# A change to a kernel

A Trainium2 kernel in raw Bass. Each change is traced through the code before it is run; then its result is given, and at the end why.

## The inputs

From the reference program:

~~~python
kernel_name = 'mk_adaln_d1_jaxref_r8_dc5eee'
_drawn_inputs = setup_inputs
def setup_inputs(seed: int=0):
    np.random.seed(seed)
    _w = jnp.asarray
    def _L0_attn_setup():
        import jax, jax.numpy as jnp
        import numpy as np
        B, S, H_DIM = (2, 256, 256)
        N_HEADS, D_HEAD = (16, 128)
        key = jax.random.key(seed)
        k1, k2, k3 = jax.random.split(key, 3)
        x = jax.random.normal(k1, (B, S, H_DIM), dtype=jnp.float32)
        w_qkv = jax.random.normal(k2, (H_DIM, 3 * N_HEADS * D_HEAD), dtype=jnp.float32) * 0.02
        w_o = jax.random.normal(k3, (N_HEADS * D_HEAD, H_DIM), dtype=jnp.float32) * 0.02
        return {'x': x, 'w_qkv': w_qkv, 'w_o': w_o}
    _L0_attn_in = _L0_attn_setup()
    def _L0_ffn_setup():
        import jax, jax.numpy as jnp
        import numpy as np
        B, L, D = (2, 128, 256)
        E, K = (8, 2)
        H, HS = (176, 352)
        key = jax.random.key(seed)
        ks = jax.random.split(key, 9)
        s = 0.02
        return {'x': jax.random.normal(ks[0], (B, L, D), dtype=jnp.float32), 'gate_w': jax.random.normal(ks[1], (E, D), dtype=jnp.float32) * s, 'w_gate': jax.random.normal(ks[2], (E, D, H), dtype=jnp.float32) * s, 'w_up': jax.random.normal(ks[3], (E, D, H), dtype=jnp.float32) * s, 'w_down': jax.random.normal(ks[4], (E, H, D), dtype=jnp.float32) * s, 'shgate_w': jax.random.normal(ks[5], (D,), dtype=jnp.float32) * s, 'shw_gate': jax.random.normal(ks[6], (D, HS), dtype=jnp.float32) * s, 'shw_up': jax.random.normal(ks[7], (D, HS), dtype=jnp.float32) * s, 'shw_down': jax.random.normal(ks[8], (HS, D), dtype=jnp.float32) * s}
    _L0_ffn_in = _L0_ffn_setup()
    _L0_c = _w((lambda *s: np.random.randn(*s).astype(np.float32) * 0.05)(8, 256))
    _L0_wmod = _w((lambda *s: np.random.randn(*s).astype(np.float32) * 0.05)(256, 6 * 256) * 256 ** (-0.5))
    _d = {'L0_attn_x': _L0_attn_in['x'], 'L0_attn_w_qkv': _L0_attn_in['w_qkv'], 'L0_attn_w_o': _L0_attn_in['w_o'], 'L0_ffn_gate_w': _L0_ffn_in['gate_w'], 'L0_ffn_w_gate': _L0_ffn_in['w_gate'], 'L0_ffn_w_up': _L0_ffn_in['w_up'], 'L0_ffn_w_down': _L0_ffn_in['w_down'], 'L0_ffn_shgate_w': _L0_ffn_in['shgate_w'], 'L0_ffn_shw_gate': _L0_ffn_in['shw_gate'], 'L0_ffn_shw_up': _L0_ffn_in['shw_up'], 'L0_ffn_shw_down': _L0_ffn_in['shw_down'], 'L0_c': _L0_c, 'L0_wmod': _L0_wmod}
    _x0 = _d['L0_attn_x']
    _d['L0_attn_x'] = jax.random.normal(jax.random.fold_in(jax.random.key(seed), 1), (8, 256, 256), dtype=_x0.dtype)
    del _x0
    return _d
def setup_inputs(seed=0):
    import zlib
    import numpy as np
    out = dict(_drawn_inputs(seed))
    spreads = {}
    factors = {'L0_ffn_gate_w': 8.0,
     'L0_ffn_w_gate': 8.0,
     'L0_ffn_w_up': 8.0,
     'L0_ffn_w_down': 8.0,
     'L0_ffn_shgate_w': 8.0,
     'L0_ffn_shw_gate': 8.0,
     'L0_ffn_shw_up': 8.0,
     'L0_ffn_shw_down': 8.0}
    for name, (base, spread) in spreads.items():
        noise = np.random.default_rng([zlib.crc32(name.encode()), seed]).standard_normal(out[name].shape)
        drawn = base * np.exp(spread * noise) if base else spread * noise
        out[name] = jnp.asarray(drawn.astype(out[name].dtype))
    for name, factor in factors.items():
        out[name] = (out[name] * factor).astype(out[name].dtype)
    return out
~~~

## The kernel

This version passes the check below. Parts that the changes do not touch are left out, as marked.

~~~python
from contextlib import ExitStack
import concourse.bass as bass
from concourse import mybir
P = 128
ALU = mybir.AluOpType
ACT = mybir.ActivationFunctionType
F32 = mybir.dt.float32
I32 = mybir.dt.int32
F32R = mybir.dt.float32r
AX_X = mybir.AxisListType.X
LN_EPS = 1e-5
NEWTON = 3
LN_LINKS = 5 + 3 * NEWTON
GATE_MIN = 0.25
SA, CA, GA, SB, CB, GB = range(6)
def adaln_block(nc, x, w_qkv, w_o, gate_w, w_gate, w_up, w_down, shgate_w, shw_gate, shw_up,
                shw_down, cond, wmod, ident_in, spread_in, order_in, out):
    B, S, D = x.shape
    HD = w_o.shape[0]
    DH = P
    NH = HD // DH
    DC = D // P
    TT = S // P
    E, _, H = w_gate.shape
    HS = shw_gate.shape[1]
    NF = E * H + HS
    FT = -(-NF // P)
    FE = E * H // P
    NT = 512
    TILES = B * S // NT
    TPT = NT // P
    BPT = NT // S
    SCALE = float(DH) ** -0.5
    G = E + 1
    GP = G + G % 2
    UNITS = B * NH
    SLOTS = 4
# ... lines 38 to 40 left out
    with ctx:
        keep, early, late = ctx.enter_context(ExitStack()), ExitStack(), ExitStack()
        top = {}
        def sb(where, name, shape, dt=F32):
            n = 4
            for s in shape[1:]:
                n *= s
            start[name] = top.get(id(where), 0)
            top[id(where)] = start[name] + n
            return where.enter_context(nc.sbuf_tensor(name, shape, dt))
        start = {}
        def skip_to(where, name):
            n = start[name] - top.get(id(where), 0)
            assert n >= 0, name
            if n:
                sb(where, f"gap{len(start)}_before_{name}", [P, n // 4])
        def sem(name):
            return ctx.enter_context(nc.semaphore(name))
        ident = sb(keep, "ident", [P, P])
# ... lines 60 to 75 left out
        h_hi = sb(early, "h_hi", [P, DC, 2 * S], F32R)
# ... lines 77 to 103 left out
        cTs = x1[:, DC * 6 + 1, 0:DC * B].rearrange("p (c b) -> p c b", c=DC)
        mtmp = x1[:, DC * 6 + 2, 0:2 * DC * B].rearrange("p (a c b) -> p a c b", a=2, c=DC)
        assert DC * 6 + 3 <= B * TT
        raws = ExitStack()
        graw = sb(raws, "graw", [P, DC, NF])
        uraw = sb(raws, "uraw", [P, DC, NF])
        draw = sb(raws, "draw", [P, FT, D])
        skip_to(raws, "qk_hi")
        spread_raw = sb(raws, "spread_raw", [2 * G, FT * P])
        raws.close()
        HEAD_BYTES = 3 * D * 4
        graw_heads, uraw_heads = (-(-start[n] // HEAD_BYTES) for n in ("uraw", "draw"))
        draw_heads = -(-(start["draw"] + FT * D * 4) // HEAD_BYTES)
        g_lo = sb(late, "g_lo", [P, DC, NF], F32R)
        u_lo = sb(late, "u_lo", [P, DC, NF], F32R)
        d_lo = sb(late, "d_lo", [P, FT, D], F32R)
        fs = sb(late, "fs", [P, NT])
        fu = sb(late, "fu", [P, 2, NT])
        skip_to(late, "wq_lo")
        g_hi = sb(late, "g_hi", [P, DC, NF], F32R)
        u_hi = sb(late, "u_hi", [P, DC, NF], F32R)
        d_hi = sb(late, "d_hi", [P, FT, D], F32R)
        rest_small = sb(late, "rest_small", [P, (start["wo_hi"] - top[id(late)]) // 4])
        skip_to(late, "wo_hi")
        h2_hi = sb(late, "h2_hi", [P, DC, B * S - NT], F32R)
        h2_lo = sb(late, "h2_lo", [P, DC, B * S - NT], F32R)
        skip_to(late, "qk_hi")
        spread = sb(late, "spread", [2 * G, FT * P], F32R)
        skip_to(late, "h_hi")
        combT = sb(late, "combT", [2 * G, B * S], F32R)
        skip_to(late, "h_next")
        late_small = sb(late, "late_small", [P, 1024])
        small_r = sb(late, "small_r", [P, 2 * DC * GP + B * TT * G], F32R)
        skip_to(late, "probs")
        f_hi = sb(late, "f_hi", [P, 2, NT], F32R)
        f_lo = sb(late, "f_lo", [P, 2, NT], F32R)
        assert top[id(late)] <= start["psum_hi"]
        gw_hi, gw_lo = (small_r[:, k * DC * GP:(k + 1) * DC * GP].rearrange("p (c g) -> p c g", c=DC)
                        for k in range(2))
        all_r = small_r[:, 2 * DC * GP:].rearrange("p (t e) -> p t e", t=B * TT)
        comb_r = [all_r[:, 0:TPT, :], all_r[:, TPT:, :]]
        y2T = h2
        x2 = xn2
        late.close()
        late.close()
        gw_sb = late_small[0:G, 0:D]
# ... lines 150 to 153 left out
        class Experts:
            def __init__(self, place, first, n, comb_r):
                off = [first]
                def small(*sizes):
                    a = off[0]
                    m = n
                    for s in sizes:
                        m *= s
                    off[0] += m
                    assert off[0] <= place.shape[1]
                    ap = place[:, a:a + m]
                    return ap.rearrange("p (t e) -> p t e", t=n) if sizes else ap
                self.n = n
                self.exps, self.probs, self.masked = small(G), small(E), small(E)
                self.sel1, self.sel2 = small(E), small(E)
                self.comb, self.comb2 = small(G), small(2 * G)
                self.m1, self.m2, self.rank, self.total = (small() for _ in range(4))
                self.comb_r = comb_r
        experts = [Experts(late_small, D + DC * GP + E, TPT, comb_r[0]),
                   Experts(rest_small, 0, B * TT - TPT, comb_r[1])]
        bank = [ctx.enter_context(nc.psum_tensor(f"bank{i}", [P, 512], F32)) for i in range(8)]
        qk_ps = [bank[i][:].rearrange("p (a s) -> p a s", a=2) for i in (0, 1)]
        s_ps = [bank[i][:].rearrange("p (t s) -> p t s", t=TT) for i in (2, 3)]
        v_ps = [bank[i][:].rearrange("p (a s) -> p a s", a=2) for i in (4, 5)]
        acc = bank[6][:].rearrange("p (c s) -> p c s", c=DC)
        tr = bank[7][:].rearrange("p (c s) -> p c s", c=2)
        cst_in = sem("cst_in")
        wmod_in = [sem(f"wmod_in{i}") for i in range(2)]
        c_tr = sem("c_tr")
        c_copied = sem("c_copied")
# ... lines 184 to 231 left out
        d_hi_done = sem("d_hi_done")
        d_lo_done = sem("d_lo_done")
        ln2_chain = sem("ln2_chain")
        xn2_done = sem("xn2_done")
        xn2_tr = sem("xn2_tr")
        h2_done = sem("h2_done")
        half2_chain = sem("half2_chain")
        h2_hi_done = sem("h2_hi_done")
        h2_lo_done = sem("h2_lo_done")
        lg_made = sem("lg_made")
        gate_chain = sem("gate_chain")
        gate_sub = sem("gate_sub")
        gate_exp = sem("gate_exp")
        comb_done = sem("comb_done")
        comb_tr = sem("comb_tr")
        combT_done = sem("combT_done")
        g_made = sem("g_made")
        u_made = sem("u_made")
        c_made = sem("c_made")
# ... lines 251 to 260 left out
        def f32(ap):
            return ap.bitcast(F32)
# ... lines 263 to 266 left out
        MODS = 6 * DC
        LAG = dict(scores=1, smax=1, exp=2, qsum_p=3, v=4, qsum=5, vals=5, split=6, wo=7)
        STEP_Y = LAG["wo"]
        STEP_YT, STEP_X1, STEP_XT, STEP_HN = STEP_Y + 2, STEP_Y + 3, STEP_Y + 4, STEP_Y + 5
        MOD_STEP = 5
        STEP_LN, STEP_LN2 = 8, 11
        def turn(b, h, lag, stage):
            bb, g = (b, h - lag) if h >= lag else (b - 1, h - lag + NH)
            if not isinstance(b, int) or (0 <= bb < B):
                stage(bb, g, bb * NH + g)
        def wait(eng, s, value):
            if not isinstance(value, int) or value > 0:
                eng.wait_ge(s, value)
        ROWS_STEP, PARTS_STEP, LOGITS_STEP, FFN_STEP = 0, 1, 2, 3
        LAST_YT, LAST_X1 = STEP_Y, STEP_Y + 1
        ROWS_AT = {2: 1, 4: 2, 7: 3}
        NORM_AT = {j: [(g, n) for n in range(a, z)] for j, g, a, z in (
            (0, 1, 0, 9), (1, 1, 9, LN_LINKS + 1), (2, 2, 0, 9), (3, 2, 9, LN_LINKS + 1),
            (5, 3, 0, 9), (6, 3, 9, LN_LINKS + 1))}
        CHOICE_AT = 10
        assert FFN_STEP + min(ROWS_AT) + 3 >= LAST_X1
        assert len(ROWS_AT) == TILES - 1 and max(ROWS_AT) + 3 <= CHOICE_AT
        def at(j, stage, after=0):
            if j - after in ROWS_AT:
                stage(ROWS_AT[j - after])
        def rows_parts(t):
            if isinstance(t, int) and t == 0:
                return h2_hi0, h2_lo0
            q = bass.ds(t * NT - NT, NT)
            return h2_hi[:, :, q], h2_lo[:, :, q]
        comb_banks = ((7,), (7, 5, 6))
        rows_banks = ((0, 1), (5, 7), (5, 6), (5, 6))
        block = ctx.enter_context(nc.Block())
        @block.sync
        def _(sp):
            sp.dma_start(ident[:], ident_in).then_inc(cst_in, 16)
            sp.dma_start(c_sb, cond).then_inc(cst_in, 16)
            wmod_v = wmod.rearrange("(c p) n -> p c n", p=P)
            sp.dma_start(x_ln[:], x_v[0]).then_inc(x_in, 16)
            sp.dma_start(wmod_sb[:, :, 0:2 * D], wmod_v[:, :, 0:2 * D]).then_inc(wmod_in[0], 16)
            def head_weights(h):
                if h >= SLOTS:
                    sp.wait_ge(w_lo_done, h - SLOTS + 1)
                    sp.wait_ge(wo_lo_done, h - SLOTS + 1)
                slot = wraw[:, h % SLOTS, :]
                dst = slot[:, 0:3 * D].rearrange("p (a c d) -> p a c d", a=3, c=DC)
                for a in range(3):
                    sp.dma_start(dst[:, a], wqkv_v[h][:, a]).then_inc(w_in[h % SLOTS], 16)
                sp.dma_start(slot[:, 3 * D:4 * D], wo_v[h]).then_inc(w_in[h % SLOTS], 16)
# ... lines 316 to 334 left out
            def feature_weights(raw, w, shw):
                for c in range(DC):
                    sp.dma_start(raw[:, c, 0:E * H].rearrange("p (e h) -> p e h", e=E),
                                 w[:, c * P:(c + 1) * P, :].rearrange("e p h -> p e h")).then_inc(fw_in, 16)
                sp.dma_start(raw[:, :, E * H:NF], shw.rearrange("(c p) h -> p c h", p=P)).then_inc(fw_in, 16)
# ... lines 340 to 356 left out
            with sp.Fori(0, TILES) as t:
                sp.wait_ge(x2_done, t + 1)
                sp.dma_start(out_v[:, bass.ds(t * TPT, TPT), :], x2[:]).then_inc(out_done, 16)
            sp.wait_ge(out_done, 16 * TILES)
        @block.tensor
        def _(pe):
            def three(dst, lhs, rhs, start, stop, skip=False):
                n = len(lhs)
                for k in range(n):
                    for m, (i, j) in enumerate(((0, 0), (1, 0), (0, 1))):
                        mm = nc.tensor.matmul(dst, lhs[k][i], rhs[k][j], start=start and k == 0 and m == 0,
                                              stop=stop and k == n - 1 and m == 2, skip_group_check=skip)
                return mm
            pe.wait_ge(cst_in, 32)
            for c in range(DC):
                mm = nc.tensor.transpose(bank[0][:, c * B:(c + 1) * B], c_sb[:, c * P:(c + 1) * P], ident[0:B, 0:B])
            mm.then_inc(c_tr, 1)
            pe.wait_ge(c_silu, 1)
            def modulations(part, ps, chunks):
                pe.wait_ge(wmod_in[part], 16)
                if part:
                    pe.wait_ge(hn_done, 1)
                for m in chunks:
                    for c in range(DC):
                        mm = nc.tensor.matmul(ps[:, m * B:(m + 1) * B], wmod_sb[:, c, m * P:(m + 1) * P],
                                              cTs[:, c, :], start=c == 0, stop=c == DC - 1)
                mm.then_inc(mod_made, 1)
            modulations(0, bank[1], range(2 * DC))
            def x_transposes(b):
                pe.wait_ge(xn_done, b + 1)
                if not isinstance(b, int) or b >= 2:
                    pe.wait_ge(x1_done, b - 1)
                elif b == 1:
                    pe.wait_ge(mod_ready, 1)
                for c in range(DC):
                    for t in range(TT):
                        mm = nc.tensor.transpose(tr[:, c, t * P:(t + 1) * P], xn[:, t, c * P:(c + 1) * P], ident[:])
                mm.then_inc(xn_tr, 1)
            def y_transposes(b):
                pe.wait_ge(y_done, b + 1)
                pe.wait_ge(hn_done, b + 2)
                if isinstance(b, int) and b == B - 1:
                    pe.wait_ge(h2_done, 2)
                for t in range(TT):
                    for c in range(DC):
                        mm = nc.tensor.transpose(tr[:, t, c * P:(c + 1) * P], yT[:, c, t * P:(t + 1) * P], ident[:])
                mm.then_inc(y_tr, 1)
            def queries_keys(b, g, u):
                if isinstance(b, int) and b == 0:
                    pe.wait_ge(w_lo_done, g + 1)
                if g == 0:
                    pe.wait_ge(h_lo_done, b + 1)
                wait(pe, qk_lo_done, u - 1)
                for a in range(2):
                    mm = three(qk_ps[g % 2][:, a, :],
                               [(wq_hi[:, g, a, c, :], wq_lo[:, g, a, c, :]) for c in range(DC)],
                               act_rows(b), True, True)
                mm.then_inc(qk_made, 1)
            def act_rows(b):
                q = bass.ds((b % 2) * S, S)
                return [(h_hi[:, c, q], h_lo[:, c, q]) for c in range(DC)]
            def scores(b, g, u):
                r = g % 2
                pe.wait_ge(qk_lo_done, u + 1)
                wait(pe, exp_done, u - 1)
                for t in range(TT):
                    q = slice(t * P, (t + 1) * P)
                    mm = three(s_ps[r][:, t, :], [(qk_hi[:, r, 0, q], qk_lo[:, r, 0, q])],
                               [(qk_hi[:, r, 1, :], qk_lo[:, r, 1, :])], True, True)
                mm.then_inc(s_made, 1)
            def values(b, g, u):
                r = g % 2
                if isinstance(b, int) and u == 0:
                    pe.wait_ge(ones_done, 1)
                wait(pe, vals_done, u - 1)
                three(v_ps[r][:, 0, :], [(wq_hi[:, g, 2, c, :], wq_lo[:, g, 2, c, :]) for c in range(DC)],
                      act_rows(b), True, True)
                pe.wait_ge(psum_lo_done, u + 1)
                nc.tensor.matmul(v_ps[r][:, 1, :], ones[:], psum_hi[:, r, :], start=True, stop=False)
                nc.tensor.matmul(v_ps[r][:, 1, :], ones[:], psum_lo[:, r, :], start=False,
                                 stop=True).then_inc(v_made, 1)
            def project(b, g, u):
                if isinstance(b, int) and b == 0:
                    pe.wait_ge(wo_lo_done, g + 1)
                if g == 0:
                    wait(pe, y_done, b)
                pe.wait_ge(o_lo_done, u + 1)
                for c in range(DC):
                    f = slice(c * P, (c + 1) * P)
                    mm = three(acc[:, c, :], [(wo_hi[:, g, f], wo_lo[:, g, f])],
                               [(o_hi[:, g % 2, :], o_lo[:, g % 2, :])], g == 0 and c == 0,
                               g == NH - 1 and c == DC - 1, skip=True)
                mm.then_inc(wo_done, 1)
            def step(b, h):
                turn(b, h, 0, queries_keys)
                if isinstance(b, int) and b == 0 and 1 <= h < MOD_STEP:
                    a, n = 2 * DC, (MODS - 2 * DC) // (MOD_STEP - 1)
                    modulations(1, bank[7], range(a + (h - 1) * n, a + h * n))
                turn(b, h, LAG["scores"], scores)
                turn(b, h, LAG["wo"], project)
                turn(b, h, LAG["v"], values)
                if h == STEP_XT and not (isinstance(b, int) and b == B):
                    x_transposes(b + 1)
                if h == STEP_YT and not (isinstance(b, int) and b == 0):
                    y_transposes(b - 1)
# ... lines 462 to 469 left out
            def gate_weights():
                pe.wait_ge(small_in, 32)
                pe.wait_ge(hn_done, B + 1)
                for c in range(DC):
                    mm = nc.tensor.transpose(bank[7][:, c * GP:c * GP + G], gw_sb[:, c * P:(c + 1) * P],
                                             ident[0:G, 0:G])
                mm.then_inc(gw_tr, 1)
            def rows_transposes(g):
                pe.wait_ge(xn2_done, g + 1)
# ... lines 479 to 486 left out
                for c in range(DC):
                    for t in range(TPT):
                        mm = nc.tensor.transpose(bank[rows_banks[g][c]][:, t * P:(t + 1) * P],
                                                 xn2[:, t, c * P:(c + 1) * P], ident[:])
                mm.then_inc(xn2_tr, 1)
            def logits(g):
                pe.wait_ge(h2_lo_done, g + 1)
                if g == 0:
                    pe.wait_ge(gw_done, 2)
                else:
                    pe.wait_ge(x1_done, B)
                for t in range(TPT):
                    q = slice(t * P, (t + 1) * P)
                    hi, low = rows_parts(g)
                    place = (g - 1) * TPT + t if g else t
                    mm = three(bank[7][:, place * GP:(place + 1) * GP],
                               [(hi[:, c, q], low[:, c, q]) for c in range(DC)],
                               [(gw_hi[:, c, :], gw_lo[:, c, :]) for c in range(DC)], True, True)
                mm.then_inc(lg_made, 1)
            def comb_transposes(w):
                pe.wait_ge(comb_done, w + 1)
                for t in range(experts[w].n):
                    ps = bank[comb_banks[w][t // TPT]]
                    mm = nc.tensor.transpose(ps[0:2 * G, (t % TPT) * P:(t % TPT + 1) * P],
                                             experts[w].comb2[:, t, :], ident[:])
                mm.then_inc(comb_tr, 1)
            def features(t, j, first):
                i = t * FT + j
                n = rows_of[j]
                f = slice(j * P, j * P + n)
                hi, low = rows_parts(t)
                rhs = [(hi[:, c, :], low[:, c, :]) for c in range(DC)]
                if first:
                    pe.wait_ge(gu_lo_done, j + 1)
                if first and j == 0:
                    pe.wait_ge(h2_lo_done, 1)
                    pe.wait_ge(qk_lo_done, UNITS)
                if not first or i:
                    pe.wait_ge(silu_done, i)
                three(bank[0][0:n, :], [(g_hi[:, c, f], g_lo[:, c, f]) for c in range(DC)], rhs,
                      True, True).then_inc(g_made, 1)
                if not first or i:
                    pe.wait_ge(fu_done, i)
                    pe.wait_ge(fc_done, i)
                three(bank[1][0:n, :], [(u_hi[:, c, f], u_lo[:, c, f]) for c in range(DC)], rhs,
                      True, True).then_inc(u_made, 1)
                if first and j == 0:
                    comb_transposes(0)
                    pe.wait_ge(combT_done, 1)
                    pe.wait_ge(spread_done, 1)
                    pe.wait_ge(exp_done, UNITS)
                elif j == 0:
                    pe.wait_ge(combT_done, 2)
                nc.tensor.matmul(bank[2][0:n, :], spread[:, f], combT[:, bass.ds(t * NT, NT)],
                                 start=True, stop=True).then_inc(c_made, 1)
            def down(t, j, first, i):
                n = rows_of[j]
                if first or j == FT - 1:
                    pe.wait_ge(d_lo_done, j + 1)
                pe.wait_ge(f_lo_done, i + 1)
                if j == 0 and isinstance(t, int) and t == 0:
                    pe.wait_ge(vals_done, UNITS)
                elif j == 0:
                    pe.wait_ge(y2_done, t)
                for c in range(DC):
                    q = slice(c * P, (c + 1) * P)
                    mm = three(acc2[c][:], [(d_hi[0:n, j, q], d_lo[0:n, j, q])],
                               [(f_hi[0:n, j % 2, :], f_lo[0:n, j % 2, :])], j == 0, j == FT - 1, skip=True)
                mm.then_inc(d_made, 1)
            def out_transposes(t):
                pe.wait_ge(y2_done, t + 1)
                if not (isinstance(t, int) and t == 0):
                    pe.wait_ge(x2_done, t)
                for k in range(TPT):
                    for c in range(DC):
                        mm = nc.tensor.transpose((tra, trb)[k // 2][:, k % 2, c * P:(c + 1) * P],
                                                 y2T[:, c, k * P:(k + 1) * P], ident[:])
                mm.then_inc(y2_tr, 1)
            for k in range(FFN_STEP + FT):
                if k <= LAG["wo"]:
                    step(B, k)
                if k == ROWS_STEP:
                    rows_transposes(0)
                    gate_weights()
                if k == LOGITS_STEP:
                    logits(0)
                j = k - FFN_STEP
                if j >= 0:
                    features(0, j, True)
                    if j:
                        down(0, j - 1, True, j - 1)
                    at(j, rows_transposes)
                    at(j, logits, 3)
                if k == LAST_YT:
                    y_transposes(B - 1)
            comb_transposes(1)
            with pe.Fori(1, TILES) as t:
                for j in range(FT):
                    features(t, j, False)
                    if j == 0:
                        down(t - 1, FT - 1, False, t * FT - 1)
                    else:
                        down(t, j - 1, False, t * FT + j - 1)
                    if j == 2:
# ... lines 591 to 594 left out
        def _(act):
            act.wait_ge(c_tr, 1)
            nc.scalar.activation(cTs, bank[0][:, 0:DC * B].rearrange("p (c b) -> p c b", c=DC),
                                 ACT.Silu).then_inc(c_silu, 1)
            def copy(dst, src):
                return nc.scalar.activation(dst, src, ACT.Copy)
            def split_head(h):
                act.wait_ge(w_in[h % SLOTS], 64 * (h // SLOTS + 1))
                raw = wraw[:, h % SLOTS, :]
                copy(wq_hi[:, h].rearrange("p a c d -> p (a c d)"), raw[:, 0:3 * D])
                copy(wo_hi[:, h, :], raw[:, 3 * D:4 * D]).then_inc(w_hi_done, 1)
            def split_qk(b, g, u):
                act.wait_ge(qk_made, u + 1)
                wait(act, s_made, u - 1)
                copy(qk_hi[:, g % 2], qk_ps[g % 2]).then_inc(qk_hi_done, 1)
            def exponentials(b, g, u):
                r = g % 2
                wait(act, psum_done, u - 1)
                act.wait_ge(nmax_done, u + 1)
                for t in range(TT):
                    e = nc.scalar.activation(probs[:, r, t, :], s_ps[r][:, t, :], ACT.Exp,
                                             bias=nmax[:, r, t:t + 1], scale=SCALE,
                                             accum_out=rsum[:, r, t:t + 1])
                e.then_inc(exp_done, 1)
            def split_psum(b, g, u):
                wait(act, v_made, u - 1)
                act.wait_ge(psum_done, u + 1)
                copy(psum_hi[:, g % 2, :], psum[:, g % 2, :]).then_inc(psum_hi_done, 1)
            def query_sums(b, g, u):
                wait(act, vals_done, u - 1)
                act.wait_ge(v_made, u + 1)
                copy(qsum[:, g % 2, :], v_ps[g % 2][:, 1, :]).then_inc(qsum_done, 1)
            def split_values(b, g, u):
                wait(act, wo_done, u - 1)
                act.wait_ge(vals_done, u + 1)
                copy(o_hi[:, g % 2, :], vals[:, g % 2, :]).then_inc(o_hi_done, 1)
            def step(b, h):
                turn(b, h, LAG["qsum"], query_sums)
                turn(b, h, LAG["split"], split_values)
                turn(b, h, LAG["exp"], exponentials)
                turn(b, h, 0, split_qk)
                turn(b, h, LAG["qsum_p"], split_psum)
                if isinstance(b, int) and b == 0 and h + 3 < NH:
                    split_head(h + 3)
# ... lines 639 to 646 left out
            def split_down(j):
                n = rows_of[j]
                if j == 0:
                    act.wait_ge(dw_in, 48)
                copy(d_hi[0:n, j, :], draw[0:n, j, :]).then_inc(d_hi_done, 1)
            def split_features(j):
                f = slice(j * P, j * P + rows_of[j])
                if j == 0:
                    act.wait_ge(fw_in, 96)
                copy(g_hi[:, :, f], graw[:, :, f])
                copy(u_hi[:, :, f], uraw[:, :, f]).then_inc(gu_hi_done, 1)
            def modulate2(g):
                act.wait_ge(xn2_tr, g + 1)
                act.wait_ge(mod_ready, 1)
                if g:
                    act.wait_ge(h2_lo_done, g)
                for c in range(DC if g else 1):
                    for k in range(BPT):
                        b, q = g * BPT + k, slice(k * S, (k + 1) * S)
                        m = nc.scalar.activation(h2[:, c, q], bank[rows_banks[g][c]][:, q], ACT.Identity,
                                                 bias=mod[:, SB, c, b:b + 1], scale=mod[:, CB, c, b:b + 1])
                m.then_inc(h2_done, 1)
            def rows2_hi(g):
                act.wait_ge(h2_done, g + 1)
                if g == 1:
                    act.wait_ge(wo_done, UNITS)
                n = DC if g else 1
                copy(rows_parts(g)[0][:, 0:n, :], h2[:, 0:n, :]).then_inc(h2_hi_done, 1)
            def gates_exp(w):
                act.wait_ge(gate_sub, w + 1)
                exps = experts[w].exps
                nc.scalar.activation(exps, exps, ACT.Exp).then_inc(gate_exp, 1)
            def comb_out(w):
                act.wait_ge(comb_tr, w + 1)
                for k, i in enumerate(comb_banks[w]):
                    m = copy(combT[:, (w + k) * NT:(w + k + 1) * NT], bank[i][0:2 * G, 0:NT])
                m.then_inc(combT_done, 1)
            def product_hi(i, j, first):
                n = rows_of[j]
                act.wait_ge(fc_done, i + 1)
                if not first or i >= 2:
                    act.wait_ge(d_made, i - 1)
                r = j % 2
                copy(f_hi[0:n, j % 2, :], fu[0:n, r, :]).then_inc(f_hi_done, 1)
            def silu(i, j, first):
                n = rows_of[j]
                act.wait_ge(g_made, i + 1)
                if not first or i:
                    act.wait_ge(fu_done, i)
                nc.scalar.activation(fs[0:n, :], bank[0][0:n, :], ACT.Silu).then_inc(silu_done, 1)
            for k in range(FFN_STEP + FT):
                if k < LAG["wo"]:
                    step(B, k)
                if k == ROWS_STEP:
                    modulate2(0)
                    rows2_hi(0)
                if k == PARTS_STEP:
                    split_features(0)
                if k == LOGITS_STEP:
                    act.wait_ge(spread_in_done, 16)
                    copy(spread[:], spread_raw[:]).then_inc(spread_done, 1)
                    gates_exp(0)
                    split_features(1)
                if k == FFN_STEP:
                    split_down(0)
                    split_down(1)
                    split_features(2)
                    silu(0, 0, True)
                    comb_out(0)
                j = k - FFN_STEP
                if j >= 0:
                    if j:
                        product_hi(j - 1, j - 1, True)
                        silu(j, j, True)
                    at(j, modulate2, 1)
                    at(j, rows2_hi, 2)
                    if j + 2 < FT:
                        split_down(j + 2)
                    if j + 3 < FT:
                        split_features(j + 3)
                    if j == CHOICE_AT:
                        gates_exp(1)
            comb_out(1)
            with act.Fori(1, TILES) as t:
                for j in range(FT):
                    i = t * FT + j
                    product_hi(i - 1, (j - 1) % FT, False)
                    silu(i, j, False)
            product_hi(TILES * FT - 1, FT - 1, False)
        @block.vector
        def _(dve):
            def lo(dst, src, hi):
                return nc.vector.tensor_tensor(dst, src, f32(hi), ALU.subtract)
            chains = {}
            def link(s, ins):
                chains[s.name] = chains.get(s.name, 0) + 1
                ins.then_inc(s, 1)
                dve.wait_ge(s, chains[s.name])
# ... lines 745 to 758 left out
            GATE_PARTS = 5
            def gate(k, src, n):
                sgn, mag = mtmp[:, 0], mtmp[:, 1]
                dve.wait_ge(mod_chain, chains[mod_chain.name])
# ... lines 763 to 796 left out
            def modulate(b):
                dve.wait_ge(xn_tr, b + 1)
                wait(dve, h_lo_done, b)
                for c in range(DC):
                    m = nc.vector.tensor_scalar(h_next[:, c, :], tr[:, c, :], mod[:, CA, c, bass.ds(b, 1)],
                                                mod[:, SA, c, bass.ds(b, 1)], ALU.mult, ALU.add)
                m.then_inc(hn_done, 1)
            def split_activations(b):
                q = bass.ds((b % 2) * S, S)
                dve.wait_ge(hn_done, b + 1)
                if not isinstance(b, int) or b >= 2:
                    dve.wait_ge(v_made, (b - 1) * NH)
                nc.vector.tensor_scalar(h_hi[:, :, q], h_next[:], 1.0, None, ALU.mult).then_inc(h_hi_done, 1)
                dve.wait_ge(h_hi_done, b + 1)
                lo(h_lo[:, :, q], h_next[:], h_hi[:, :, q]).then_inc(h_lo_done, 1)
            for n in range(LN_LINKS + 1):
                normalise(0, n)
# ... lines 814 to 818 left out
            split_activations(0)
            nc.vector.tensor_scalar(ones[:], ident[:], 0.0, 1.0, ALU.mult, ALU.add).then_inc(ones_done, 1)
            def split_qk(b, g, u):
                dve.wait_ge(qk_hi_done, u + 1)
                lo(qk_lo[:, g % 2], qk_ps[g % 2], qk_hi[:, g % 2]).then_inc(qk_lo_done, 1)
            def row_max(b, g, u):
                r = g % 2
                dve.wait_ge(s_made, u + 1)
                nc.vector.tensor_reduce(smax[:, r, :], s_ps[r], AX_X, ALU.max).then_inc(smax_done, 1)
                dve.wait_ge(smax_done, u + 1)
                nc.vector.tensor_scalar(nmax[:, r, :], smax[:, r, :], -SCALE, None, ALU.mult).then_inc(nmax_done, 1)
            def row_inverse(b, g, u):
                dve.wait_ge(exp_done, u + 1)
                nc.vector.reciprocal(rinv[:, g % 2, :], rsum[:, g % 2, :]).then_inc(rinv_done, 1)
            def half_sum(b, g, u):
                r = g % 2
                dve.wait_ge(rinv_done, u + 1)
                nc.vector.tensor_scalar(psum_half[:, r, :], probs[:, r, 0, :], rinv[:, r, 0:1], None,
                                        ALU.mult).then_inc(half_done, 1)
            def full_sum(b, g, u):
                r = g % 2
                wait(dve, psum_lo_done, u - 1)
                dve.wait_ge(half_done, u + 1)
                nc.vector.scalar_tensor_tensor(psum[:, r, :], probs[:, r, 1, :], rinv[:, r, 1:2],
                                               psum_half[:, r, :], ALU.mult, ALU.add).then_inc(psum_done, 1)
            def times_v(b, g, u):
                r = g % 2
                wait(dve, o_lo_done, u - 1)
                dve.wait_ge(qsum_done, u + 1)
                nc.vector.tensor_tensor(vals[:, r, :], v_ps[r][:, 0, :], qsum[:, r, :],
                                        ALU.mult).then_inc(vals_done, 1)
            def gated_output(b):
                dve.wait_ge(wo_done, (b + 1) * NH)
                wait(dve, y_tr, b)
                for c in range(DC):
                    m = nc.vector.tensor_scalar(yT[:, c, :], acc[:, c, :], mod[:, GA, c, bass.ds(b, 1)],
                                                None, ALU.mult)
                m.then_inc(y_done, 1)
            def residual1(b):
                dve.wait_ge(y_tr, b + 1)
                dve.wait_ge(xres_in, 16 * (b + 1))
                nc.vector.tensor_tensor(x1[:, bass.ds(TT * b, TT), :], x_res[:], tr, ALU.add).then_inc(x1_done, 1)
# ... lines 861 to 873 left out
            def output_weights_lo(h):
                dve.wait_ge(w_hi_done, h + 1)
                lo(wo_lo[:, h, :], wraw[:, h % SLOTS, 3 * D:4 * D], wo_hi[:, h, :]).then_inc(wo_lo_done, 1)
# ... lines 877 to 883 left out
                def then_part(k):
                    n = (h - MOD_STEP) * STAGES + k
                    if not some and 0 <= n <= 2 * GATE_PARTS:
                        other_modulations(n)
                    n = (h - STEP_LN) * STAGES + k
                    if not last and 0 <= n <= LN_LINKS:
                        normalise(b + 1, n)
                    n = (h - STEP_LN2) * STAGES + k
                    if isinstance(b, int) and b == B - 1 and 0 <= n <= LN_LINKS:
                        normalise2(0, n)
# ... lines 894 to 937 left out
            STAGES = 6
# ... lines 939 to 945 left out
            def modulate_half():
                dve.wait_ge(xn2_tr, 1)
                for k in range(BPT):
                    q = slice(k * S, (k + 1) * S)
                    m = nc.vector.tensor_scalar(h2[:, 1, q], bank[rows_banks[0][1]][:, q],
                                                mod[:, CB, 1, k:k + 1], mod[:, SB, 1, k:k + 1], ALU.mult, ALU.add)
                m.then_inc(half2_chain, 1)
                dve.wait_ge(half2_chain, 1)
                nc.vector.tensor_copy(h2_hi0[:, 1, :], h2[:, 1, :]).then_inc(half2_chain, 1)
                dve.wait_ge(half2_chain, 2)
                lo(h2_lo0[:, 1, :], h2[:, 1, :], h2_hi0[:, 1, :])
            def rows2_lo():
                dve.wait_ge(h2_hi_done, 1)
                lo(h2_lo0[:, 0, :], h2[:, 0, :], h2_hi0[:, 0, :]).then_inc(h2_lo_done, 1)
            def choose(w, part):
                x = experts[w]
                n, pr = x.n, x.probs
                tt, ts, red = nc.vector.tensor_tensor, nc.vector.tensor_scalar, nc.vector.tensor_reduce
                def wide(ap):
                    return ap.unsqueeze(2).to_broadcast([P, n, E])
                def largest(src, m, sel):
                    link(gate_chain, red(m, src, AX_X, ALU.max))
                    link(gate_chain, tt(sel, src, wide(m), ALU.is_equal))
                    link(gate_chain, tt(sel, sel, order.to_broadcast([P, n, E]), ALU.mult))
                    link(gate_chain, red(x.rank, sel, AX_X, ALU.max))
                    link(gate_chain, tt(sel, sel, wide(x.rank), ALU.is_equal))
                if part == 0:
                    dve.wait_ge(lg_made, TILES if w else 1)
                    logit = bank[7][:, 0:n * GP].rearrange("p (t e) -> p t e", t=n)
                    link(gate_chain, red(x.m1, logit[:, :, 0:E], AX_X, ALU.max))
                    link(gate_chain, tt(x.exps[:, :, 0:E], logit[:, :, 0:E], wide(x.m1), ALU.subtract))
                    ts(x.exps[:, :, E:G], logit[:, :, E:G], -1.0, None, ALU.mult).then_inc(gate_sub, 1)
                elif part == 1:
                    dve.wait_ge(gate_exp, w + 1)
                    link(gate_chain, red(x.total, x.exps[:, :, 0:E], AX_X, ALU.add))
                    link(gate_chain, nc.vector.reciprocal(x.total, x.total))
                    link(gate_chain, tt(pr, x.exps[:, :, 0:E], wide(x.total), ALU.mult))
# ... lines 983 to 1001 left out
            def product_lo(i, j):
                n = rows_of[j]
                dve.wait_ge(f_hi_done, i + 1)
                r = j % 2
                lo(f_lo[0:n, j % 2, :], fu[0:n, r, :], f_hi[0:n, j % 2, :]).then_inc(f_lo_done, 1)
            def product(i, j, first):
                n = rows_of[j]
                r = j % 2
                if not first or i >= 2:
                    dve.wait_ge(f_lo_done, i - 1)
                dve.wait_ge(silu_done, i + 1)
                dve.wait_ge(u_made, i + 1)
                nc.vector.tensor_tensor(fu[0:n, r, :], fs[0:n, :], bank[1][0:n, :], ALU.mult).then_inc(fu_done, 1)
                dve.wait_ge(fu_done, i + 1)
                dve.wait_ge(c_made, i + 1)
                nc.vector.tensor_tensor(fu[0:n, r, :], fu[0:n, r, :], bank[2][0:n, :], ALU.mult).then_inc(fc_done, 1)
            def scaled_output(t):
                dve.wait_ge(d_made, (t + 1) * FT)
                if not (isinstance(t, int) and t == 0):
                    dve.wait_ge(y2_tr, t)
                for c in range(DC):
                    for k in range(BPT):
                        q = slice(k * S, (k + 1) * S)
                        m = nc.vector.tensor_scalar(y2T[:, c, q], bank[3 + c][:, q],
                                                    mod[:, GB, c, bass.ds(BPT * t + k, 1)], None, ALU.mult)
                m.then_inc(y2_done, 1)
            def residual(t):
                dve.wait_ge(y2_tr, t + 1)
                if not (isinstance(t, int) and t == 0):
                    dve.wait_ge(out_done, 16 * t)
                for k in range(2):
                    src = bank[5 + k][:].rearrange("p (c s) -> p c s", c=2)
                    m = nc.vector.tensor_tensor(x2[:, 2 * k:2 * k + 2, :], x1[:, bass.ds(t * TPT + 2 * k, 2), :],
                                                src, ALU.add)
                m.then_inc(x2_done, 1)
            def gate_weights():
                dve.wait_ge(gw_tr, 1)
                gps = bank[7][:, 0:DC * GP].rearrange("p (c g) -> p c g", c=DC)
                link(gate_chain, nc.vector.memset(gwT, 0.0))
                link(gate_chain, nc.vector.tensor_copy(gwT[:, :, 0:G], gps[:, :, 0:G]))
                nc.vector.tensor_copy(gw_hi, gwT).then_inc(gw_done, 1)
                dve.wait_ge(gw_done, 1)
                lo(gw_lo, gwT, gw_hi).then_inc(gw_done, 1)
            for k in range(FFN_STEP + FT):
                if k < STEP_Y:
# ... lines 1047 to 1086 left out
        def _(pool):
            def split_head(h):
                pool.wait_ge(w_hi_done, h + 1)
                raw = wraw[:, h % SLOTS, :]
                nc.gpsimd.tensor_tensor(wq_lo[:, h].rearrange("p a c d -> p (a c d)"), raw[:, 0:3 * D],
                                        f32(wq_hi[:, h].rearrange("p a c d -> p (a c d)")),
                                        ALU.subtract).then_inc(w_lo_done, 1)
            def split_psum(b, g, u):
                r = g % 2
                pool.wait_ge(psum_hi_done, u + 1)
                nc.gpsimd.tensor_tensor(psum_lo[:, r, :], psum[:, r, :], f32(psum_hi[:, r, :]),
                                        ALU.subtract).then_inc(psum_lo_done, 1)
            def split_values(b, g, u):
                r = g % 2
                pool.wait_ge(o_hi_done, u + 1)
                nc.gpsimd.tensor_tensor(o_lo[:, r, :], vals[:, r, :], f32(o_hi[:, r, :]),
                                        ALU.subtract).then_inc(o_lo_done, 1)
            def step(b, h):
                turn(b, h, LAG["split"], split_values)
                turn(b, h, LAG["qsum_p"], split_psum)
# ... lines 1107 to 1115 left out
            def split_features(j):
                f = slice(j * P, j * P + rows_of[j])
                pool.wait_ge(gu_hi_done, j + 1)
                nc.gpsimd.tensor_tensor(g_lo[:, :, f], graw[:, :, f], f32(g_hi[:, :, f]), ALU.subtract)
                nc.gpsimd.tensor_tensor(u_lo[:, :, f], uraw[:, :, f], f32(u_hi[:, :, f]),
                                        ALU.subtract).then_inc(gu_lo_done, 1)
            def split_down(j):
                n = rows_of[j]
                pool.wait_ge(d_hi_done, j + 1)
                nc.gpsimd.tensor_tensor(d_lo[0:n, j, :], draw[0:n, j, :], f32(d_hi[0:n, j, :]),
                                        ALU.subtract).then_inc(d_lo_done, 1)
            def rows2_lo(g):
                pool.wait_ge(h2_hi_done, g + 1)
                hi, low = rows_parts(g)
                nc.gpsimd.tensor_tensor(low[:], h2[:], f32(hi[:]), ALU.subtract).then_inc(h2_lo_done, 1)
            for k in range(FT + FFN_STEP):
                if k < LAG["split"]:
# ... lines 1133 to 1141 left out
_INS = ["L0_attn_x", "L0_attn_w_qkv", "L0_attn_w_o", "L0_ffn_gate_w", "L0_ffn_w_gate", "L0_ffn_w_up",
        "L0_ffn_w_down", "L0_ffn_shgate_w", "L0_ffn_shw_gate", "L0_ffn_shw_up", "L0_ffn_shw_down",
        "L0_c", "L0_wmod"]
def kernel(**inputs):
# ... lines 1146 to 1149 left out
    experts, _, hidden = arrays["L0_ffn_w_gate"].shape
# ... lines 1151 to 1158 left out
    arrays["order"] = np.tile(ranks, (P, 1))
    nc = bacc.Bacc("TRN2", target_bir_lowering=False, num_devices=1)
    args = [nc.dram_tensor(f"in_{n}", a.shape, mybir.dt.from_np(a.dtype), kind="ExternalInput").ap()
            for n, a in arrays.items()]
    out = nc.dram_tensor("out", arrays["L0_attn_x"].shape, F32, kind="ExternalOutput").ap()
# ... lines 1164 to 1167 left out
~~~

## The check

Each version is built for the chip and then run in the instruction-level simulator with its race detector on. The run must end, and the outputs must be finite and agree with the reference within bounds. A version can fail by a data race, a semaphore race, a deadlock, NaN or inf, wrong values, a read of memory that it has not written, or a refusal by the build. The simulator fills memory that was never written with NaN and refuses most reads of bytes that still belong to an earlier tile.

## Change 1, to the kernel above

~~~diff
--- before.py
+++ after.py
@@ -110,6 +110,8 @@
         draw = sb(raws, "draw", [P, FT, D])
         skip_to(raws, "qk_hi")
         spread_raw = sb(raws, "spread_raw", [2 * G, FT * P])
+        skip_to(raws, "h_hi")
+        logitsT = sb(raws, "logitsT", [GP, B * S])
         raws.close()
         HEAD_BYTES = 3 * D * 4
         graw_heads, uraw_heads = (-(-start[n] // HEAD_BYTES) for n in ("uraw", "draw"))
@@ -132,7 +134,7 @@
         skip_to(late, "h_hi")
         combT = sb(late, "combT", [2 * G, B * S], F32R)
         skip_to(late, "h_next")
-        late_small = sb(late, "late_small", [P, 1024])
+        late_small = sb(late, "late_small", [P, 1200])
         small_r = sb(late, "small_r", [P, 2 * DC * GP + B * TT * G], F32R)
         skip_to(late, "probs")
         f_hi = sb(late, "f_hi", [P, 2, NT], F32R)
@@ -169,8 +171,9 @@
                 self.comb, self.comb2 = small(G), small(2 * G)
                 self.m1, self.m2, self.rank, self.total = (small() for _ in range(4))
                 self.comb_r = comb_r
-        experts = [Experts(late_small, D + DC * GP + E, TPT, comb_r[0]),
+        experts = [Experts(late_small[:, 0:late_small.shape[1] - NT], D + DC * GP + E, TPT, comb_r[0]),
                    Experts(rest_small, 0, B * TT - TPT, comb_r[1])]
+        logitsT0 = late_small[0:GP, late_small.shape[1] - NT:]
         bank = [ctx.enter_context(nc.psum_tensor(f"bank{i}", [P, 512], F32)) for i in range(8)]
         qk_ps = [bank[i][:].rearrange("p (a s) -> p a s", a=2) for i in (0, 1)]
         s_ps = [bank[i][:].rearrange("p (t s) -> p t s", t=TT) for i in (2, 3)]
@@ -238,6 +241,8 @@
         half2_chain = sem("half2_chain")
         h2_hi_done = sem("h2_hi_done")
         h2_lo_done = sem("h2_lo_done")
+        lgT_made = sem("lgT_made")
+        lgT_done = sem("lgT_done")
         lg_made = sem("lg_made")
         gate_chain = sem("gate_chain")
         gate_sub = sem("gate_sub")
@@ -294,6 +299,8 @@
                 return h2_hi0, h2_lo0
             q = bass.ds(t * NT - NT, NT)
             return h2_hi[:, :, q], h2_lo[:, :, q]
+        def logit_bank(g):
+            return bank[7 if g else 0][0:GP, :]
         comb_banks = ((7,), (7, 5, 6))
         rows_banks = ((0, 1), (5, 7), (5, 6), (5, 6))
         block = ctx.enter_context(nc.Block())
@@ -495,13 +502,15 @@
                     pe.wait_ge(gw_done, 2)
                 else:
                     pe.wait_ge(x1_done, B)
-                for t in range(TPT):
-                    q = slice(t * P, (t + 1) * P)
-                    hi, low = rows_parts(g)
-                    place = (g - 1) * TPT + t if g else t
-                    mm = three(bank[7][:, place * GP:(place + 1) * GP],
-                               [(hi[:, c, q], low[:, c, q]) for c in range(DC)],
-                               [(gw_hi[:, c, :], gw_lo[:, c, :]) for c in range(DC)], True, True)
+                    pe.wait_ge(lgT_done, g)
+                hi, low = rows_parts(g)
+                three(logit_bank(g), [(gw_hi[:, c, :], gw_lo[:, c, :]) for c in range(DC)],
+                      [(hi[:, c, :], low[:, c, :]) for c in range(DC)], True, True).then_inc(lgT_made, 1)
+            def logit_transposes(w):
+                pe.wait_ge(lgT_done, TILES if w else 1)
+                for t in range(experts[w].n):
+                    src = logitsT[:, (TPT + t) * P:(TPT + t + 1) * P] if w else logitsT0[:, t * P:(t + 1) * P]
+                    mm = nc.tensor.transpose(bank[7][:, t * GP:(t + 1) * GP], src, ident[0:GP, 0:GP])
                 mm.then_inc(lg_made, 1)
             def comb_transposes(w):
                 pe.wait_ge(comb_done, w + 1)
@@ -570,13 +579,16 @@
                     gate_weights()
                 if k == LOGITS_STEP:
                     logits(0)
+                    logit_transposes(0)
                 j = k - FFN_STEP
                 if j >= 0:
                     features(0, j, True)
+                    at(j, logits, 3)
                     if j:
                         down(0, j - 1, True, j - 1)
+                    if j == CHOICE_AT:
+                        logit_transposes(1)
                     at(j, rows_transposes)
-                    at(j, logits, 3)
                 if k == LAST_YT:
                     y_transposes(B - 1)
             comb_transposes(1)
@@ -672,6 +684,9 @@
                     act.wait_ge(wo_done, UNITS)
                 n = DC if g else 1
                 copy(rows_parts(g)[0][:, 0:n, :], h2[:, 0:n, :]).then_inc(h2_hi_done, 1)
+            def logits_out(g):
+                act.wait_ge(lgT_made, g + 1)
+                copy(logitsT[:, g * NT:(g + 1) * NT] if g else logitsT0, logit_bank(g)).then_inc(lgT_done, 1)
             def gates_exp(w):
                 act.wait_ge(gate_sub, w + 1)
                 exps = experts[w].exps
@@ -705,6 +720,7 @@
                 if k == LOGITS_STEP:
                     act.wait_ge(spread_in_done, 16)
                     copy(spread[:], spread_raw[:]).then_inc(spread_done, 1)
+                    logits_out(0)
                     gates_exp(0)
                     split_features(1)
                 if k == FFN_STEP:
@@ -724,6 +740,7 @@
                         split_down(j + 2)
                     if j + 3 < FT:
                         split_features(j + 3)
+                    at(j, logits_out, 3)
                     if j == CHOICE_AT:
                         gates_exp(1)
             comb_out(1)
@@ -970,7 +987,7 @@
                     link(gate_chain, red(x.rank, sel, AX_X, ALU.max))
                     link(gate_chain, tt(sel, sel, wide(x.rank), ALU.is_equal))
                 if part == 0:
-                    dve.wait_ge(lg_made, TILES if w else 1)
+                    dve.wait_ge(lg_made, w + 1)
                     logit = bank[7][:, 0:n * GP].rearrange("p (t e) -> p t e", t=n)
                     link(gate_chain, red(x.m1, logit[:, :, 0:E], AX_X, ALU.max))
                     link(gate_chain, tt(x.exps[:, :, 0:E], logit[:, :, 0:E], wide(x.m1), ALU.subtract))
~~~

### Trace

1. The hunks, in order.
- `raws` gains `logitsT`, [10, 2048] F32, 8192 B per partition at `h_hi`.
- `late_small` grows from 1024 to 1200 floats (+704 B), and `small_r` slides with it.
- Experts 0 gets columns 0:688. `logitsT0` is partitions 0:10, columns 688:1200.
- Semaphores `lgT_made` and `lgT_done` are new. `logit_bank` is bank 0 for g=0, else bank 7.
- PE `logits` now makes [10, 512]. `logit_transposes(w)` writes bank 7 and increments `lg_made`.
- PE order: `logits` moves before `down` and `rows_transposes`; `logit_transposes(1)` sits at j=10.
- ACT gains `logits_out` at k=2 and at j=5, 7, 10.
- DVE waits `lg_made >= w + 1`.

2. Constants: B=8, DC=2, NF=1760, FT=14, TILES=4, TPT=4, G=9, GP=10. Experts 0 starts at 256+20+8=284. Its sizes are 36+32+32+32+32+36+72+16=288, so it ends at 572, below 688. The assertion in `small` holds and `logitsT0` does not meet the expert scratch.

3. Is the space sum safe? From `h_next`, the late stack needs 4800 + 184·4 = 5536 B before `probs`, against 4832 B before. The declarations between `h_next` and `probs` are left out, so the `skip_to(late, "probs")` assertion cannot be summed. For `logitsT`, `combT` already spans 8192 B from `h_hi` before `skip_to(late, "h_next")`, and `spread` has the size of `spread_raw` before `h_hi`. That placement fits.

4. Operands of the new matmul: stationary `gw_hi[:, c, :]` is [128, 10], moving `hi[:, c, :]` is [128, 512], both F32R, and the output is [10, 512] fp32. That is 2048 B, exactly one bank, which the Trainium skill's PSUM page allows. The product is the logits transposed, with the same three hi/lo terms. Row 9 is zero because `gwT` is memset before its nine columns are copied. The transpose input is [10, 128] with `ident[0:GP, 0:GP]`, giving [128, 10] at columns t·10; t=11 ends at 120. DVE reads `0:n * GP` in the same layout.

5. g=0, bank 0 at k=2. Who read it last? `rows_transposes(0)` filled banks 0 and 1, and ACT `modulate2(0)` read bank 0 before `h2_done`. The chain goes `h2_hi_done` 1, DVE `rows2_lo`, `h2_lo_done` 1, and PE waits for that. Next, `features(0, 0)` overwrites bank 0 at k=3. It has no wait on the copy itself, but `logit_transposes(0)` ahead of it on PE holds `pe.wait_ge(lgT_done, 1)`, an ACT completion increment. Ordered.

6. Bank 7 at k=2: `gate_weights` put its transposes there. `logits(0)` waits `gw_done` 2, after DVE read them, and `logit_transposes(0)` follows. DVE waits `lg_made` 1.

7. g=1..3. `ROWS_AT` plus 3 gives j=5, 7, 10. `logits(1)` waits `h2_lo_done` 2, `x1_done` 8 and `lgT_done` 1. `x1_done` 8 means `residual1(7)` has read `tr` in bank 7. `logits(2)` waits `lgT_done` 2, `logits(3)` waits 3, so each bank 7 overwrite follows the prior ACT copy. `logit_transposes(1)` waits 4. All three slices, columns 512:2048, are written, and t=0..11 reads from (4+t)·128=512 up to 2048. No unwritten byte is read.

8. `logitsT` shares bytes with `combT`. Does the data collide? `comb_out(0)` writes columns 0:512, and `features(0, j)` reads only those. `logitsT` uses only 512:2048. `comb_out(1)` writes 512:2048 after `comb_tr` 2, which PE raises after `logit_transposes(1)`; the TensorE page states that matmuls complete in program order. The old attention data there is dead too: `logits(1)` waits `x1_done` 8 and follows every `values` on PE. The collision suspicion closes.

9. `logitsT0` covers bytes 2752..4800 past `h_next`, written at k=2. Bytes 2288..4096 were declared to `late_small` but not used by Experts 0. Could an early tensor such as a preloaded residual input still be live there at k=2? Its neighbours' names are left out. The new tail 4096..4800 lies in bytes that held `small_r` during the same phase, so those were free then. The shifted `small_r` reaches 704 B further, into an unseen area. Nothing printed shows a conflict.

10. Deadlock at k=2. PE blocks on `lgT_done` 1. ACT reaches `logits_out(0)` after `step(B, 2)` and the spread copy. `query_sums` for u=125 needs `v_made` 126, issued by PE at k=1. `split_psum` for u=127 needs `v_made` 126 and `psum_done` 128 from DVE, whose input `exp_done` 128 comes from ACT k=1. None needs PE work behind the block. The DVE placement of `choose(0, 0)` is partly unseen; no printed line makes a loop.

11. j=5: `logits(1)` now precedes `down(0, 4)`. Could its waits need that down? `product_hi(4)` needs `d_made` 3, from j=3. `silu(5)` needs `g_made` 6, already issued by `features(0, 5)`. `product(5)` needs `f_lo_done` 4 and `c_made` 6. `residual1(7)` needs `y_tr` 8, issued at k=7. None needs `d_made` 5.

12. j=7: `logits(2)` precedes `rows_transposes(3)`. It needs `h2_lo_done` 3, from rows 2 transposed at j=4, modulated at j=5 and split at j=6. The rows 3 transposes use banks 5 and 6, so the swap leaves bank 7 alone.

13. j=10: PE waits `lgT_done` 4 after `down(0, 9)`. ACT passes `product_hi(9)` (`fc_done` 10, `d_made` 8), `silu(10)` (`g_made` 11, `fu_done` 10), the splits, then `logits_out(3)`. `gates_exp(1)` comes after it and waits `gate_sub` 2. The old kernel already required `product_lo(9)` on DVE before `lg_made` 4, so DVE has supplied `fc_done` 10 before blocking in `choose(1, 0)`. The chain ends.

14. Semaphores: `lgT_made` rises only on PE, `lgT_done` only on ACT, `lg_made` only twice on PE. DVE waits 1 then 2, which matches; no wait can be met by another increment.

15. Weighing: the riskiest printed access is the bank 0 reuse at k=3, closed by `pe.wait_ge(lgT_done, TILES if w else 1)`. What remains open is the unseen layout between `h_next` and `probs`: a refusal by the assertion, or a clobbered early buffer. Nothing printed shows either, so the forecast is a pass.

Verdict before the run: it passes the check (chance of passing: 77 in 100).

### Result

The version passed the check.

## Why change 1 passed

A near version read memory that it had not written, or went out of bounds:

~~~text
RuntimeError: Attempt to read data for sbuf tensor h_hi (id: 20) accessed memory that's potentially conflicting with
  - logitsT (line 50, 
~~~

From that version to this one:

~~~diff
--- before.py
+++ after.py
@@ -135,5 +135,5 @@
         combT = sb(late, "combT", [2 * G, B * S], F32R)
         skip_to(late, "h_next")
-        late_small = sb(late, "late_small", [P, 1024])
+        late_small = sb(late, "late_small", [P, 1200])
         small_r = sb(late, "small_r", [P, 2 * DC * GP + B * TT * G], F32R)
         skip_to(late, "probs")
@@ -172,6 +172,7 @@
                 self.m1, self.m2, self.rank, self.total = (small() for _ in range(4))
                 self.comb_r = comb_r
-        experts = [Experts(late_small, D + DC * GP + E, TPT, comb_r[0]),
+        experts = [Experts(late_small[:, 0:late_small.shape[1] - NT], D + DC * GP + E, TPT, comb_r[0]),
                    Experts(rest_small, 0, B * TT - TPT, comb_r[1])]
+        logitsT0 = late_small[0:GP, late_small.shape[1] - NT:]
         bank = [ctx.enter_context(nc.psum_tensor(f"bank{i}", [P, 512], F32)) for i in range(8)]
         qk_ps = [bank[i][:].rearrange("p (a s) -> p a s", a=2) for i in (0, 1)]
@@ -509,7 +510,6 @@
                 pe.wait_ge(lgT_done, TILES if w else 1)
                 for t in range(experts[w].n):
-                    q = (w * TPT + t) * P
-                    mm = nc.tensor.transpose(bank[7][:, t * GP:(t + 1) * GP], logitsT[:, q:q + P],
-                                             ident[0:GP, 0:GP])
+                    src = logitsT[:, (TPT + t) * P:(TPT + t + 1) * P] if w else logitsT0[:, t * P:(t + 1) * P]
+                    mm = nc.tensor.transpose(bank[7][:, t * GP:(t + 1) * GP], src, ident[0:GP, 0:GP])
                 mm.then_inc(lg_made, 1)
             def comb_transposes(w):
@@ -687,5 +687,5 @@
             def logits_out(g):
                 act.wait_ge(lgT_made, g + 1)
-                copy(logitsT[:, g * NT:(g + 1) * NT], logit_bank(g)).then_inc(lgT_done, 1)
+                copy(logitsT[:, g * NT:(g + 1) * NT] if g else logitsT0, logit_bank(g)).then_inc(lgT_done, 1)
             def gates_exp(w):
                 act.wait_ge(gate_sub, w + 1)
~~~

The easiest break is the early copy for rows 0. `logitsT` starts at `h_hi`. Its columns 0:512 are bytes 0 to 2048, which are `h_hi[:, 0, :]` (2·S = 512 floats).

At k=2 PE issues `logits(0)`, then `logit_transposes(0)`, which holds `pe.wait_ge(lgT_done, 1)`. `LAG["v"]` is 4, so `values` for head 15 of batch 7 (u=127) is issued only at k=3. It reads `act_rows(7)`, which is columns 256:512 of each chunk.

The near version wrote `logitsT[:, g * NT:(g + 1) * NT]` for g=0 too. That overwrote partitions 0 to 9 of the chunk before PE's last read. The message names the pair: a read of `h_hi` conflicting with `logitsT`. That it is this `values` read is likely, since the message gives no instruction.

Here the copy goes to `logitsT[:, g * NT:(g + 1) * NT] if g else logitsT0`, and `logitsT0` is the tail of the enlarged `late_small`. The copies for g=1 to 3 do land in `logitsT`, but each waits for `lgT_made` 2 or more. That is raised from j=5 (k=8), behind every `values` on PE; the Trainium skill's TensorE page states that matmuls complete in program order. The deciding rule, that bytes may be reused only after their last read, comes from the message and the code.

On a chip. No chip run of this version is shown, and a pass in the simulator leaves that open.

The trace in hindsight. Step 8 decided it: "`logitsT` uses only 512:2048" and `logits(1)` "follows every `values` on PE". It did not say that rows 0 would fail there, because `values` for u=127 is still due at k=3. Step 15 ranked bank 0 as the riskiest access instead.

Step 9 goes beyond the print in "held `small_r` during the same phase, so those were free then". The declaration covers 4096 to 4832, but the printed writes by k=2 are only `gw_hi` and `gw_lo`, 160 B. The rest is `all_r`, whose writes are left out.

Steps 3 and 9 rested on left-out declarations between `h_next` and `probs`. The result settles both for the simulator: the layout builds and no conflict was reported. It also settles the deadlock doubt of step 10.

To carry over. When a new buffer is laid over an operand of a pipelined stage, check each slice's first write against the last lagged read of the old operand (here `LAG["v"]` puts head 15 at k=3), not only against the new tenant of the same bytes.
